# First version of a fused block: layernorm, diagonal attention, shared FFN and a sorted top-2 expert FFN with a pipelined tile loop over five engines

A Trainium2 kernel in raw Bass, reviewed for correctness before it was run.

## The reference

~~~python
import numpy as np
import jax
import jax.numpy as jnp
def _softmax(x, axis=-1):
    return jax.nn.softmax(x, axis=axis)
def _gelu(x):
    return jax.nn.gelu(x, approximate=True)
def _silu(x):
    return jax.nn.silu(x)
def _sigmoid(x):
    return jax.nn.sigmoid(x)
def _layernorm(x, axis=-1, eps=1e-05):
    m = jnp.mean(x, axis=axis, keepdims=True)
    v = jnp.var(x, axis=axis, keepdims=True)
    return (x - m) / jnp.sqrt(v + eps)
def _scatter_add(tgt, idx, src, axis=0):
    return tgt.at[idx].add(src)
def _segment_sum(src, seg, n):
    return jax.ops.segment_sum(src, seg, n)
kernel_name = 'mk_prb_d1_jaxref_r8_3d9be5'
def setup_inputs(seed: int=0):
    np.random.seed(seed)
    _w = jnp.asarray
    def _L0_attn_setup():
        import jax, jax.numpy as jnp
        import numpy as np
        HEADS = 16
        key = jax.random.key(seed)
        k1, k2, k3, k4 = jax.random.split(key, 4)
        C, T, E = (8, 512, 128)
        D = E // HEADS
        x = jax.random.normal(k1, (C, T, E), dtype=jnp.float32)
        Wq = jax.random.normal(k2, (D, D), dtype=jnp.float32) * (1.0 / np.sqrt(D))
        Wk = jax.random.normal(k3, (D, D), dtype=jnp.float32) * (1.0 / np.sqrt(D))
        Wv = jax.random.normal(k4, (D, D), dtype=jnp.float32) * (1.0 / np.sqrt(D))
        return {'x': x, 'Wq': Wq, 'Wk': Wk, 'Wv': Wv}
    _L0_attn_in = _L0_attn_setup()
    def _L0_ffn_setup():
        import jax, jax.numpy as jnp
        import numpy as np
        DIM = 128
        INTER = 176
        N_EXPERTS = 16
        TOPK = 2
        N_SHARED = 2
        SHARED_INTER = N_SHARED * INTER
        ROUTE_SCALE = 1.0
        key = jax.random.key(seed)
        ks = jax.random.split(key, 16)
        s = 0.02
        return {'x': jax.random.normal(ks[0], (2, 256, DIM), dtype=jnp.float32), 'gate_w': jax.random.normal(ks[1], (DIM, N_EXPERTS), dtype=jnp.float32) * s, 'gate_b': jnp.zeros((N_EXPERTS,), dtype=jnp.float32), 'w1': jax.random.normal(ks[2], (N_EXPERTS, DIM, INTER), dtype=jnp.float32) * s, 'b1': jnp.zeros((N_EXPERTS, INTER), dtype=jnp.float32), 'w3': jax.random.normal(ks[3], (N_EXPERTS, DIM, INTER), dtype=jnp.float32) * s, 'b3': jnp.zeros((N_EXPERTS, INTER), dtype=jnp.float32), 'w2': jax.random.normal(ks[4], (N_EXPERTS, INTER, DIM), dtype=jnp.float32) * s, 'b2': jnp.zeros((N_EXPERTS, DIM), dtype=jnp.float32), 'sw1': jax.random.normal(ks[5], (DIM, SHARED_INTER), dtype=jnp.float32) * s, 'sb1': jax.random.normal(ks[6], (SHARED_INTER,), dtype=jnp.float32) * s, 'sw3': jax.random.normal(ks[7], (DIM, SHARED_INTER), dtype=jnp.float32) * s, 'sb3': jax.random.normal(ks[8], (SHARED_INTER,), dtype=jnp.float32) * s, 'sw2': jax.random.normal(ks[9], (SHARED_INTER, DIM), dtype=jnp.float32) * s, 'sb2': jax.random.normal(ks[10], (DIM,), dtype=jnp.float32) * s}
    _L0_ffn_in = _L0_ffn_setup()
    _d = {'L0_attn_x': _L0_attn_in['x'], 'L0_attn_Wq': _L0_attn_in['Wq'], 'L0_attn_Wk': _L0_attn_in['Wk'], 'L0_attn_Wv': _L0_attn_in['Wv'], 'L0_ffn_gate_w': _L0_ffn_in['gate_w'], 'L0_ffn_gate_b': _L0_ffn_in['gate_b'], 'L0_ffn_w1': _L0_ffn_in['w1'], 'L0_ffn_b1': _L0_ffn_in['b1'], 'L0_ffn_w3': _L0_ffn_in['w3'], 'L0_ffn_b3': _L0_ffn_in['b3'], 'L0_ffn_w2': _L0_ffn_in['w2'], 'L0_ffn_b2': _L0_ffn_in['b2'], 'L0_ffn_sw1': _L0_ffn_in['sw1'], 'L0_ffn_sb1': _L0_ffn_in['sb1'], 'L0_ffn_sw3': _L0_ffn_in['sw3'], 'L0_ffn_sb3': _L0_ffn_in['sb3'], 'L0_ffn_sw2': _L0_ffn_in['sw2'], 'L0_ffn_sb2': _L0_ffn_in['sb2']}
    _x0 = _d['L0_attn_x']
    _d['L0_attn_x'] = jax.random.normal(jax.random.fold_in(jax.random.key(seed), 1), (16, 256, 128), dtype=_x0.dtype)
    del _x0
    return _d
def reference(L0_attn_x, L0_attn_Wq, L0_attn_Wk, L0_attn_Wv, L0_ffn_gate_w, L0_ffn_gate_b, L0_ffn_w1, L0_ffn_b1, L0_ffn_w3, L0_ffn_b3, L0_ffn_w2, L0_ffn_b2, L0_ffn_sw1, L0_ffn_sb1, L0_ffn_sw3, L0_ffn_sb3, L0_ffn_sw2, L0_ffn_sb2):
    def _L0_attn_ref(x, Wq, Wk, Wv):
        import jax, jax.numpy as jnp
        import numpy as np
        HEADS = 16
        C, T, E = x.shape
        H = HEADS
        D = E // H
        xr = x.reshape(C, T, H, D)
        q = jnp.einsum('cthd,ed->cthe', xr, Wq)
        k = jnp.einsum('cthd,ed->cthe', xr, Wk)
        v = jnp.einsum('cthd,ed->cthe', xr, Wv)
        diag_scores = jnp.einsum('cthd,cthd->cth', q, k) / jnp.sqrt(jnp.asarray(E, x.dtype))
        probs = jax.nn.softmax(diag_scores, axis=0)
        vsum = v.sum(axis=1)
        attn = probs[..., None] * vsum[:, None, :, :]
        return attn.reshape(C, T, E)
    def _L0_ffn_ref(x, gate_w, gate_b, w1, b1, w3, b3, w2, b2, sw1, sb1, sw3, sb3, sw2, sb2):
        import jax, jax.numpy as jnp
        import numpy as np
        DIM = 128
        INTER = 176
        N_EXPERTS = 16
        TOPK = 2
        N_SHARED = 2
        SHARED_INTER = N_SHARED * INTER
        ROUTE_SCALE = 1.0
        shape = x.shape
        xf = x.reshape(-1, DIM)
        logits = xf @ gate_w + gate_b
        scores = jax.nn.softmax(logits.astype(jnp.float32), axis=-1)
        top_vals, top_idx = jax.lax.top_k(scores, TOPK)
        weights = (top_vals * ROUTE_SCALE).astype(x.dtype)
        cw = (jax.nn.one_hot(top_idx, N_EXPERTS, dtype=x.dtype) * weights[..., None]).sum(axis=1)
        h = jnp.einsum('td,edh->teh', xf, w1) + b1
        g = jnp.einsum('td,edh->teh', xf, w3) + b3
        a = jax.nn.silu(h) * g
        y = jnp.einsum('teh,ehd,te->td', a, w2, cw) + cw @ b2
        z = jax.nn.silu(xf @ sw1 + sb1) * (xf @ sw3 + sb3) @ sw2 + sb2
        return (y + z).reshape(shape)
    x = L0_attn_x
    xn = _layernorm(x, axis=-1)
    x = x + _L0_attn_ref(xn, L0_attn_Wq, L0_attn_Wk, L0_attn_Wv) + _L0_ffn_ref(xn, L0_ffn_gate_w, L0_ffn_gate_b, L0_ffn_w1, L0_ffn_b1, L0_ffn_w3, L0_ffn_b3, L0_ffn_w2, L0_ffn_b2, L0_ffn_sw1, L0_ffn_sb1, L0_ffn_sw3, L0_ffn_sb3, L0_ffn_sw2, L0_ffn_sb2)
    return x
_drawn_inputs = setup_inputs
def setup_inputs(seed=0):
    import zlib
    import numpy as np
    out = dict(_drawn_inputs(seed))
    spreads = {'L0_ffn_gate_b': (0.0, 0.8),
     'L0_ffn_b1': (0.0, 0.8),
     'L0_ffn_b3': (0.0, 0.8),
     'L0_ffn_b2': (0.0, 0.8)}
    factors = {'L0_ffn_gate_w': 7.468,
     'L0_ffn_w1': 8.0,
     'L0_ffn_w3': 8.0,
     'L0_ffn_w2': 8.0,
     'L0_ffn_sw1': 8.0,
     'L0_ffn_sb1': 8.0,
     'L0_ffn_sw3': 8.0,
     'L0_ffn_sb3': 8.0,
     'L0_ffn_sw2': 8.0,
     'L0_ffn_sb2': 18.143}
    for name, (base, spread) in spreads.items():
        noise = np.random.default_rng([zlib.crc32(name.encode()), seed]).standard_normal(out[name].shape)
        drawn = base * np.exp(spread * noise) if base else spread * noise
        out[name] = jnp.asarray(drawn.astype(out[name].dtype))
    for name, factor in factors.items():
        out[name] = (out[name] * factor).astype(out[name].dtype)
    return out
~~~

## The kernel

A first version; none has passed the check yet.

The kernel computes the layernorm, the per-token diagonal attention and the shared FFN in groups of four token tiles. It then sorts each token's two expert picks into 80 expert-pure slots of 128 rows through a DRAM scatter. A software-pipelined loop runs the experts slot by slot, with gathered rows carrying their own destination row and weight, and scatters the weighted results to `ydram`. A last pass adds both expert rows to the residual and stores the output.

~~~python
import concourse.bass as bass
from concourse import mybir
from contextlib import ExitStack
ALU = mybir.AluOpType
ACT = mybir.ActivationFunctionType
AX = mybir.AxisListType
F32 = mybir.dt.float32
BF16 = mybir.dt.bfloat16
I32 = mybir.dt.int32
U32 = mybir.dt.uint32
P = 128
C, T = 16, 256
N = C * T
NT = N // P
GT = 4
NG = NT // GT
GW = GT * P
H, D = 16, 8
NE, F = 16, 176
FH = F // 2
F2 = 2 * F
SF = 352
SCH = [(0, 128), (128, 128), (256, 96)]
NB = len(SCH)
NS = 80
UN = 4
ROW = P + 2
EPS = 1e-5
BIG = 3.0e38
NBIAS = NE * (F2 + P)
K_ID, K_BLK, K_U, K_ONE = 0, 128, 256, 384
K_BO = 512
K_REV = K_BO + H
K_TILE = K_REV + NE
K_TOK = K_TILE + NS
K_PAD = K_TOK + NT
K_EPS = K_PAD + NS
KW = K_EPS + 2
NY = 2 * N + NS * P
class Chain:
    def __init__(self, eng, sem):
        self.eng, self.sem, self.base, self.n = eng, sem, 0, 0
    def did(self, ins):
        ins.then_inc(self.sem, 1)
        self.n += 1
    def sync(self, ins=None):
        if ins is not None:
            self.did(ins)
        self.eng.wait_ge(self.sem, self.base + self.n)
    def turn(self, start, it, per):
        self.base, self.n = start + it * per, 0
    def after(self, total):
        self.base, self.n = 0, total
def build(nc, d):
    ctx = ExitStack()
    with ctx:
        def sb(name, shape, dt=F32):
            return ctx.enter_context(nc.sbuf_tensor(name, shape, dt))
        def sem(name):
            return ctx.enter_context(nc.semaphore(name))
        xslot = nc.dram_tensor("xslot", (NS * P, ROW), F32).ap()
        ydram = nc.dram_tensor("ydram", (NY, P), F32).ap()
        bdram = nc.dram_tensor("bdram", (3, NBIAS), BF16).ap()
        kc = sb("kc", [P, KW])
        ubf = sb("ubf", [P, P], BF16)
        obf = sb("obf", [P, P], BF16)
        X = sb("X", [P, NT, P])
        XR = sb("XR", [P, NT, ROW])
        xnT = sb("xnT", [P, N])
        xns = sb("xns", [P, 2, GT, P])
        xTs = sb("xTs", [P, 2, GW])
        prod = sb("prod", [P, 2, GW])
        st = sb("st", [P, NT, 6])
        mv = sb("mv", [P, NT, 2])
        rstd = sb("rstd", [P, NT])
        xsum = sb("xsum", [P, C])
        wqk = sb("wqk", [P, 3, P])
        wbd = sb("wbd", [P, 3, P])
        mbd = sb("mbd", [P, P])
        gw = sb("gw", [P, NE])
        gb = sb("gb", [P, NE])
        sb2 = sb("sb2", [P, P])
        sw1 = sb("sw1", [P, SF])
        sw3 = sb("sw3", [P, SF])
        sw2 = sb("sw2", [P, NB, P])
        sbc = sb("sbc", [P, NB, 2])
        fw = sb("fw", [P, NS * ROW])
        fill = fw[:, :].rearrange("p (s r) -> p s r", r=ROW)
        w13 = fw[:, 0:NE * F2]
        w2 = fw[0:FH, NE * F2:NE * (F2 + 2 * P)]
        braw = sb("braw", [P, NBIAS // P])
        bres = sb("bres", [P, NBIAS // P])
        bprt = sb("bprt", [P, 3, NBIAS // P], BF16)
        bsp = sb("bsp", [3, NBIAS], BF16)
        Vb = sb("Vb", [P, C, P])
        lg = sb("lg", [P, NT, NE])
        ex = sb("ex", [P, NT, NE])
        sd = sb("sd", [P, C, 2 * H])
        pr = sb("pr", [P, C, 2 * H])
        at = sb("at", [P, 2, 2, P])
        eq = sb("eq", [P, NT, NE])
        lg2 = sb("lg2", [P, NT, NE])
        m1 = sb("m1", [P, NT, NE])
        m2 = sb("m2", [P, NT, NE])
        mbf = sb("mbf", [P, NT, NE], BF16)
        tj = sb("tj", [P, NE, NT])
        gj = sb("gj", [P, NE, NT])
        one = sb("one", [P, NE * NT])
        slot = sb("slot", [P, NT, NE])
        sm = sb("sm", [P, 8, NT])
        se = sb("se", [P, 8, NE])
        ntl = sb("ntl", [P, NE], I32)
        idx = sb("idx", [P, 2, NT], I32)
        ecmp = sb("ecmp", [1, NS, NE])
        emf = sb("emf", [1, NS])
        emi = sb("emi", [1, NS], I32)
        sS = sb("sS", [P, 2, NB, GW])
        sG = sb("sG", [P, 2, NB, GW])
        Qv = sG[:].rearrange("p b c w -> p (b c w)")[:, 0:C * P].rearrange("p (c e) -> p c e", c=C)
        yl = sS[:].rearrange("p b c w -> p (b c w)")[:, 0:4 * GW].rearrange("p (b k w) -> p b k w", b=2, k=2)
        ob = sS[:].rearrange("p b c w -> p (b c w)")[:, 4 * GW:6 * GW].rearrange("p (b w) -> p b w", b=2)
        RX = sb("RX", [P, UN, ROW])
        meta = sb("meta", [P, UN, 2])
        rxT = sb("rxT", [P, 2, P])
        sg = sb("sg", [P, 2, F])
        ra = sb("ra", [P, 2, F])
        raT = sb("raT", [FH, 2, 2 * P])
        yb = sb("yb", [P, UN, P])
        PS = ctx.enter_context(nc.psum_tensor("PS", [P, 8, 512], F32))
        MX, MX2, R1, R2, SUM, CW1, CW2 = range(7)
        NEX, TLF, PIN, BAS, OFF = range(5)
        ident = kc[:, K_ID:K_ID + P]
        rev_b = kc[:, K_REV:K_REV + NE].rearrange("p (a e) -> p a e", a=1).to_broadcast([P, NT, NE])
        def over_e(col):
            return col.rearrange("p (t a) -> p t a", a=1).to_broadcast([P, NT, NE])
        l_x = [sem(f"l_x{g}") for g in range(NG)]
        x_in = sem("x_in")
        l_kc, l_ws, l_sh, l_w13, l_w2, l_b = (sem(n) for n in ("l_kc", "l_ws", "l_sh", "l_w13", "l_w2", "l_b"))
        cd, ca, cp = sem("cd"), sem("ca"), sem("cp")
        k_bf, k_wbd, k_mbd, k_bprt = sem("k_bf"), sem("k_wbd"), sem("k_mbd"), sem("k_bprt")
        d_bst, d_bld, d_fill = sem("d_bst"), sem("d_bld"), sem("d_fill")
        s_var, s_std, s_xn, s_xr, s_tp, s_xt, s_xc = (sem(n) for n in ("s_var", "s_std", "s_xn", "s_xr", "s_tp", "s_xt", "s_xc"))
        s_y, s_pr, s_sc = sem("s_y"), sem("s_pr"), sem("s_sc")
        s_lg, s_dl, s_ds, s_exg, s_exa, s_q, s_v, s_vb = (sem(n) for n in ("s_lg", "s_dl", "s_ds", "s_exg", "s_exa", "s_q", "s_v", "s_vb"))
        s_m, s_rk, s_em, s_idx, s_cw = (sem(n) for n in ("s_m", "s_rk", "s_em", "s_idx", "s_cw"))
        s_up, s_sg, s_sm, s_z, s_za = (sem(n) for n in ("s_up", "s_sg", "s_sm", "s_z", "s_za"))
        s_at, s_ax, s_x2 = sem("s_at"), sem("s_ax"), sem("s_x2")
        d_sc = [sem("d_sc0"), sem("d_sc1")]
        d_rx = [sem(f"d_rx{u}") for u in range(UN)]
        d_y = [sem(f"d_y{u}") for u in range(UN)]
        r_meta, r_tp, r_xt, r_up, r_sg, r_a, r_at, r_att, r_dn, r_y = (
            sem(n) for n in ("r_meta", "r_tp", "r_xt", "r_up", "r_sg", "r_a", "r_at", "r_att", "r_dn", "r_y"))
        d_yl = [sem("d_yl0"), sem("d_yl1")]
        d_o = [sem("d_o0"), sem("d_o1")]
        s_f1, s_f2 = sem("s_f1"), sem("s_f2")
        x_v = d["x"].rearrange("(t p) e -> p t e", p=P)
        out_v = d["out"].rearrange("(t p) e -> p t e", p=P)
        y_v = ydram[0:2 * N, :].rearrange("(k t p) e -> k p t e", k=2, p=P)
        xs_v = xslot.rearrange("(s p) r -> s p r", p=P)
        def j_turn(j, u, ahead):
            return loop_it[0] + (u + ahead) // UN
        loop_it = [None]
        def steps(eng, run, chain=None, per=0):
            turns = (NS - 4) // UN
            for j in (-1, 0, 1):
                run(j, j, True)
            start = chain.n if chain else 0
            with eng.Fori(0, turns) as it:
                loop_it[0] = it
                if chain:
                    chain.turn(start, it, per)
                for u in range(2, 2 + UN):
                    run(it * UN + u, u, False)
            if chain:
                chain.after(start + turns * per)
            for j in range(2 + turns * UN, NS + 4):
                run(j, j, True)
        def has(j, fixed):
            return not fixed or 0 <= j < NS
        block = ctx.enter_context(nc.Block())
        @block.sync
        def _(sp):
            sp.dma_start(kc[:], d["kc"]).then_inc(l_kc, 16)
            for g in range(NG):
                sp.dma_start(X[:, g * GT:(g + 1) * GT, :], x_v[:, g * GT:(g + 1) * GT, :]).then_inc(l_x[g], 16)
                if g == 0:
                    sp.dma_start(wqk[:].rearrange("p a b -> p (a b)"), d["wqk"]).then_inc(l_ws, 16)
                    sp.dma_start(gw[:], d["gate_w"]).then_inc(l_ws, 16)
                    sp.dma_start(gb[:], d["gate_b"].to_broadcast([P, NE])).then_inc(l_ws, 16)
                    sp.dma_start(sb2[:], d["sb2"].to_broadcast([P, P])).then_inc(l_ws, 16)
                    sp.dma_start(braw[:], d["biases"]).then_inc(l_b, 16)
            sp.dma_start(sw1[:], d["sw1"]).then_inc(l_sh, 16)
            sp.dma_start(sw3[:], d["sw3"]).then_inc(l_sh, 16)
            sp.dma_start(sw2[:, 0:2, :], d["sw2"][0:256, :].rearrange("(c p) n -> p c n", p=P)).then_inc(l_sh, 16)
            sp.dma_start(sw2[0:96, 2, :], d["sw2"][256:SF, :]).then_inc(l_sh, 16)
            sp.dma_start(sbc[:, 0:2, :], d["sb_a"]).then_inc(l_sh, 16)
            sp.dma_start(sbc[0:96, 2:3, :], d["sb_b"]).then_inc(l_sh, 16)
            for g in range(NG):
                sp.wait_ge(l_x[g], 16)
                sp.sem_inc(x_in, 1)
            sp.wait_ge(d_fill, 16)
            sp.dma_start(w13, d["w13"]).then_inc(l_w13, 16)
            sp.dma_start(w2, d["w2"]).then_inc(l_w2, 16)
            sp.wait_ge(k_bprt, 1)
            for k in range(3):
                sp.dma_start(bdram[k].rearrange("(p w) -> p w", p=P), bprt[:, k, :]).then_inc(d_bst, 16)
            sp.wait_ge(d_bst, 48)
            sp.dma_start(bsp[:], bdram).then_inc(d_bld, 16)
            sp.wait_ge(d_sc[0], 16 * NT)
            sp.wait_ge(d_sc[1], 16 * NT)
            def load(j, u, turn):
                if turn is not None:
                    sp.wait_ge(r_tp, j - UN + 1)
                    sp.wait_ge(r_meta, j - UN + 1)
                sp.dma_start(RX[:, u, :], xs_v[j]).then_inc(d_rx[u], 16)
            for u in range(UN):
                load(u, u, None)
            with sp.Fori(0, NS // UN - 1) as it:
                for u in range(UN):
                    load((it + 1) * UN + u, u, it)
            for u in range(UN):
                sp.wait_ge(d_y[u], 16 * (NS // UN))
            def fetch(g, b, first):
                if not first:
                    sp.wait_ge(s_f2, g - 1)
                sp.dma_start(yl[:, b, 0, :].rearrange("p (t e) -> p t e", t=GT),
                             y_v[0][:, bass.ds(g * GT, GT), :]).then_inc(d_yl[b], 16)
                sp.dma_start(yl[:, b, 1, :].rearrange("p (t e) -> p t e", t=GT),
                             y_v[1][:, bass.ds(g * GT, GT), :]).then_inc(d_yl[b], 16)
            fetch(0, 0, True)
            fetch(1, 1, True)
            with sp.Fori(0, NG // 2 - 1) as it:
                for b in range(2):
                    fetch(it * 2 + 2 + b, b, False)
            for b in range(2):
                sp.wait_ge(d_o[b], 16 * (NG // 2))
        @block.gpsimd
        def _(pool):
            ch = Chain(pool, cp)
            pool.memset(one[:], 1.0)
            ch.did(pool.memset(fw[:, :], 0.0))
            pool.wait_ge(l_kc, 16)
            ch.sync()
            ch.did(pool.tensor_copy(fill[:, :, P:P + 1].bitcast(I32),
                                    kc[:, K_PAD:K_PAD + NS].bitcast(I32).rearrange("p (s a) -> p s a", a=1)))
            ch.did(pool.tensor_copy(XR[:, :, P:P + 1].bitcast(I32),
                                    kc[:, K_TOK:K_TOK + NT].bitcast(I32).rearrange("p (s a) -> p s a", a=1)))
            ch.sync()
            pool.dma_start(xslot.rearrange("(p s) r -> p (s r)", p=P),
                           fw[:, :]).then_inc(d_fill, 16)
            with pool.Fori(0, NG // 2) as it:
                for b in range(2):
                    g = it * 2 + b
                    pool.wait_ge(s_xn, g + 1)
                    pool.tensor_copy(XR[:, bass.ds(g * GT, GT), 0:P], xns[:, b]).then_inc(s_xr, 1)
                    pool.wait_ge(s_xt, 2 * g + 2)
                    pool.tensor_copy(xnT[:, bass.ds(g * GW, GW)], xTs[:, b]).then_inc(s_xc, 1)
            pool.tensor_tensor(Qv, xsum[:].rearrange("p (c a) -> p c a", a=1).to_broadcast([P, C, P]),
                               wbd[:, 2:3, :].to_broadcast([P, C, P]), ALU.mult).then_inc(s_q, 1)
            pool.tensor_tensor(X[:], X[:], sb2[:].rearrange("p (a e) -> p a e", a=1).to_broadcast([P, NT, P]),
                               ALU.add).then_inc(s_x2, 1)
            pool.wait_ge(d_fill, 16)
            pool.wait_ge(s_idx, 2)
            for k in range(2):
                pool.wait_ge(s_cw, k + 1)
                for t in range(NT):
                    pool.indirect_dma_start(xslot, bass.IndirectOffsetOnAxis(ap=idx[:, k, t:t + 1], axis=0),
                                            XR[:, t, :], None).then_inc(d_sc[k], 16)
            def run(j, u, fixed):
                if has(j + 1, fixed):
                    v = (u + 1) % UN
                    turn = (j + 1) // UN if fixed else None
                    pool.wait_ge(d_rx[v], 16 * (turn + 1) if fixed else j_turn(j, u, 1) * 16 + 16)
                    pool.wait_ge(r_y, max(j + 2 - UN, 0) if fixed else j + 2 - UN)
                    pool.tensor_copy(meta[:, v, :], RX[:, v, P:ROW]).then_inc(r_meta, 1)
                if has(j - 3, fixed):
                    v = (u - 3) % UN
                    pool.wait_ge(r_y, j - 2)
                    pool.wait_ge(r_meta, j - 2)
                    pool.indirect_dma_start(ydram, bass.IndirectOffsetOnAxis(ap=meta[:, v, 0:1].bitcast(I32), axis=0),
                                            yb[:, v, :], None).then_inc(d_y[v], 16)
            steps(pool, run)
            with pool.Fori(0, NG // 2) as it:
                for b in range(2):
                    g = it * 2 + b
                    pool.wait_ge(d_yl[b], it * 32 + 32)
                    pool.tensor_tensor(yl[:, b, 0, :], yl[:, b, 0, :], yl[:, b, 1, :], ALU.add).then_inc(s_f1, 1)
        @block.vector
        def _(dve):
            ch = Chain(dve, cd)
            dve.wait_ge(l_kc, 16)
            dve.tensor_copy(ubf[:], kc[:, K_U:K_U + P])
            dve.tensor_copy(obf[:], kc[:, K_ONE:K_ONE + P]).then_inc(k_bf, 1)
            with dve.Fori(0, NG) as g:
                dve.wait_ge(x_in, g + 1)
                for t in range(GT):
                    ins = dve.bn_stats(st[:, bass.ds(g * GT + t, 1), :].rearrange("p a s -> p (a s)"),
                                       X[:, bass.ds(g * GT + t, 1), :].rearrange("p a s -> p (a s)"))
                ch.turn(0, g, 1)
                ch.sync(ins)
                for t in range(GT):
                    ins = dve.bn_aggr(mv[:, bass.ds(g * GT + t, 1), :].rearrange("p a s -> p (a s)"),
                                      st[:, bass.ds(g * GT + t, 1), :].rearrange("p a s -> p (a s)"))
                ins.then_inc(s_var, 1)
            ch.after(NG)
            dve.wait_ge(l_ws, 64)
            dve.tensor_tensor(wbd[:], wqk[:], kc[:, K_BLK:K_BLK + P].rearrange("p (a b) -> p a b", a=1)
                              .to_broadcast([P, 3, P]), ALU.mult).then_inc(k_wbd, 1)
            dve.wait_ge(s_std, 1)
            ch.sync(dve.reciprocal(rstd[:], rstd[:]))
            def norm(g, b, first):
                if not first:
                    dve.wait_ge(s_tp, g - 1)
                    dve.wait_ge(s_xr, g - 1)
                for t in range(GT):
                    ins = dve.tensor_scalar(
                        xns[:, b, t, :], X[:, bass.ds(g * GT + t, 1), :].rearrange("p a s -> p (a s)"),
                        mv[:, bass.ds(g * GT + t, 1), 0:1].rearrange("p a s -> p (a s)"),
                        rstd[:, bass.ds(g * GT + t, 1)], ALU.subtract, ALU.mult)
                ins.then_inc(s_xn, 1)
            def products(g, b, first):
                dve.wait_ge(s_y, g + 1)
                if not first:
                    dve.wait_ge(s_sc, g - 1)
                dve.tensor_tensor(prod[:, b, :], PS[:, 2 + b, :], xTs[:, b, :], ALU.mult).then_inc(s_pr, 1)
            norm(0, 0, True)
            norm(1, 1, True)
            for b in range(2):
                norm(2 + b, b, False)
                products(b, b, True)
            with dve.Fori(1, NG // 2 - 1) as it:
                for b in range(2):
                    norm(it * 2 + 2 + b, b, False)
                    products(it * 2 + b, b, False)
            for b in range(2):
                products(NG - 2 + b, b, False)
            dve.wait_ge(s_sc, NG)
            psL = PS[:, 4, :].rearrange("p (t e) -> p t e", e=NE)
            psS = PS[:, 5, :].rearrange("p (c r) -> p c r", c=C)
            dve.tensor_tensor(lg[:], psL, gb[:].rearrange("p (a e) -> p a e", a=1).to_broadcast([P, NT, NE]),
                              ALU.add).then_inc(s_lg, 1)
            mxa = se[:, 6:8, :].rearrange("p a e -> p (a e)")
            ch.did(dve.tensor_reduce(mxa, psS.rearrange("p c r -> p r c"), AX.X, ALU.max))
            dve.wait_ge(s_lg, 1)
            ch.sync(dve.tensor_reduce(sm[:, MX, :], lg[:], AX.X, ALU.max))
            dve.tensor_tensor(ex[:], lg[:], over_e(sm[:, MX, :]), ALU.subtract).then_inc(s_dl, 1)
            dve.tensor_tensor(sd[:], psS, mxa.rearrange("p (a r) -> p a r", a=1).to_broadcast([P, C, 2 * H]),
                              ALU.subtract).then_inc(s_ds, 1)
            def pick(logits, mx, r, m):
                ch.sync(dve.tensor_tensor(eq[:], logits[:], over_e(sm[:, mx, :]), ALU.is_equal))
                ch.sync(dve.tensor_tensor(eq[:], eq[:], rev_b, ALU.mult))
                ch.sync(dve.tensor_reduce(sm[:, r, :], eq[:], AX.X, ALU.max))
                ch.sync(dve.tensor_tensor(m[:], over_e(sm[:, r, :]), rev_b, ALU.is_equal))
            pick(lg, MX, R1, m1)
            ch.sync(dve.scalar_tensor_tensor(out=lg2[:].rearrange("p t e -> p (t e)"), in0=m1[:].rearrange("p t e -> p (t e)"),
                                             scalar=-BIG, in1=lg[:].rearrange("p t e -> p (t e)"), op0=ALU.mult, op1=ALU.add))
            ch.sync(dve.tensor_reduce(sm[:, MX2, :], lg2[:], AX.X, ALU.max))
            pick(lg2, MX2, R2, m2)
            dve.tensor_tensor(mbf[:], m1[:], m2[:], ALU.add).then_inc(s_m, 1)
            dve.wait_ge(s_exg, 1)
            ch.did(dve.tensor_reduce(sm[:, SUM, :], ex[:], AX.X, ALU.add))
            ch.sync(dve.tensor_tensor(eq[:], ex[:], m2[:], ALU.mult))
            ch.did(dve.tensor_reduce(sm[:, CW2, :], eq[:], AX.X, ALU.add))
            ch.sync(dve.reciprocal(sm[:, CW1, :], sm[:, SUM, :]))
            ch.did(dve.tensor_tensor(sm[:, CW2, :], sm[:, CW2, :], sm[:, CW1, :], ALU.mult))
            dve.tensor_copy(XR[:, :, P + 1:P + 2], sm[:, CW1, :].rearrange("p (t a) -> p t a", a=1)).then_inc(s_cw, 1)
            dve.wait_ge(s_rk, 1)
            ch.sync(dve.tensor_copy(tj[:], PS[:, 7, :].rearrange("p (t e) -> p e t", e=NE)))
            tjf, gjf = tj[:].rearrange("p e t -> p (e t)"), gj[:].rearrange("p e t -> p (e t)")
            ch.did(dve.tensor_tensor_scan(gjf, one[:], tjf, 0.0, ALU.mult, ALU.add))
            ch.sync(dve.tensor_reduce(se[:, NEX, :], tj[:], AX.X, ALU.add))
            ch.did(dve.tensor_tensor(gj[:], gj[:], tj[:], ALU.subtract))
            ch.sync(dve.tensor_scalar(ntl[:], se[:, NEX, :], 127.0, None, ALU.add))
            ch.sync(dve.tensor_scalar(ntl[:], ntl[:], 7, None, ALU.arith_shift_right))
            ch.sync(dve.tensor_copy(se[:, TLF, :], ntl[:]))
            ch.sync(dve.tensor_tensor_scan(se[:, PIN, :], one[:, 0:NE], se[:, TLF, :], 0.0, ALU.mult, ALU.add))
            ch.sync(dve.tensor_tensor(se[:, BAS, :], se[:, PIN, :], se[:, TLF, :], ALU.subtract))
            ch.sync(dve.scalar_tensor_tensor(out=se[:, OFF, :], in0=se[:, BAS, :], scalar=float(P),
                                             in1=gj[:, :, 0], op0=ALU.mult, op1=ALU.subtract))
            ch.sync(dve.tensor_tensor(slot[:], gj[:].rearrange("p e t -> p t e"),
                                      se[:, OFF:OFF + 1, :].to_broadcast([P, NT, NE]), ALU.add))
            ch.sync(dve.tensor_tensor(slot[:], slot[:], PS[:, 6, :].rearrange("p (t e) -> p t e", e=NE), ALU.add))
            ch.did(dve.tensor_tensor(eq[:], slot[:], m1[:], ALU.mult))
            ch.sync(dve.tensor_tensor(lg2[:], slot[:], m2[:], ALU.mult))
            ch.did(dve.tensor_reduce(sm[:, R1, :], eq[:], AX.X, ALU.add))
            ch.sync(dve.tensor_reduce(sm[:, R2, :], lg2[:], AX.X, ALU.add))
            dve.tensor_copy(idx[:, 0, :], sm[:, R1, :]).then_inc(s_idx, 1)
            dve.tensor_copy(idx[:, 1, :], sm[:, R2, :]).then_inc(s_idx, 1)
            ch.sync(dve.tensor_tensor(
                ecmp[:], kc[0:1, K_TILE:K_TILE + NS].rearrange("p (s a) -> p s a", a=1).to_broadcast([1, NS, NE]),
                se[0:1, PIN:PIN + 1, :].to_broadcast([1, NS, NE]), ALU.is_ge))
            ch.sync(dve.tensor_reduce(emf[:], ecmp[:], AX.X, ALU.add))
            dve.tensor_scalar(emi[:], emf[:], float(NE - 1), None, ALU.min).then_inc(s_em, 1)
            dve.wait_ge(l_b, 16)
            ch.sync(dve.tensor_copy(bprt[:, 0, :], braw[:]))
            ch.sync(dve.tensor_tensor(bres[:], braw[:], bprt[:, 0, :], ALU.subtract))
            ch.sync(dve.tensor_copy(bprt[:, 1, :], bres[:]))
            ch.sync(dve.tensor_tensor(bres[:], bres[:], bprt[:, 1, :], ALU.subtract))
            dve.tensor_copy(bprt[:, 2, :], bres[:]).then_inc(k_bprt, 1)
            def gated(g, b):
                for c, (_, m) in enumerate(SCH):
                    dve.wait_ge(s_sg, 2 * (g * NB + c) + 2)
                    dve.tensor_tensor(sS[0:m, b, c, :], sS[0:m, b, c, :], sG[0:m, b, c, :], ALU.mult).then_inc(s_sm, 1)
            def add_z(g, b):
                dve.wait_ge(s_z, g + 1)
                v = X[:, bass.ds(g * GT, GT), :].rearrange("p t e -> p (t e)")
                dve.tensor_tensor(v, PS[:, 4 + b, :], v, ALU.add).then_inc(s_za, 1)
            gated(0, 0)
            gated(1, 1)
            dve.wait_ge(s_x2, 1)
            add_z(0, 0)
            add_z(1, 1)
            dve.wait_ge(d_sc[0], 16 * NT)
            rowno = XR[:, :, P:P + 1].bitcast(I32)
            ch.did(dve.tensor_scalar(rowno, rowno, N, None, ALU.add))
            dve.wait_ge(cd, ch.n)
            dve.tensor_copy(XR[:, :, P + 1:P + 2], sm[:, CW2, :].rearrange("p (t a) -> p t a", a=1)).then_inc(s_cw, 1)
            dve.wait_ge(s_exa, 1)
            asum = se[:, 4:6, :].rearrange("p a e -> p (a e)")
            ch.sync(dve.tensor_reduce(asum, pr[:].rearrange("p c r -> p r c"), AX.X, ALU.add))
            ch.sync(dve.reciprocal(asum, asum))
            ch.sync(dve.tensor_tensor(pr[:], pr[:], asum.rearrange("p (a r) -> p a r", a=1).to_broadcast([P, C, 2 * H]), ALU.mult))
            dve.wait_ge(s_vb, C // GT)
            dve.wait_ge(s_za, 2)
            start = ch.n
            with dve.Fori(0, C) as c:
                ch.turn(start, c, 2)
                prv = pr[:, bass.ds(c, 1), :].rearrange("p a (b h) -> p (a b) h", b=2).rearrange(
                    "p b (h a) -> p b h a", a=1).to_broadcast([P, 2, H, D])
                vbv = Vb[:, bass.ds(c, 1), :].rearrange("p a (h e) -> p a h e", h=H).to_broadcast([P, 2, H, D])
                ch.sync(dve.tensor_tensor(at[:, 0].rearrange("p b (h e) -> p b h e", h=H), prv, vbv, ALU.mult))
                xv = X[:, bass.ds(c * 2, 2), :]
                ch.sync(dve.tensor_tensor(xv, xv, at[:, 0], ALU.add))
            ch.after(start + 2 * C)
            with dve.Fori(1, NG // 2) as it:
                for b in range(2):
                    gated(it * 2 + b, b)
                for b in range(2):
                    add_z(it * 2 + b, b)
            def run(j, u, fixed):
                if has(j - 0, fixed):
                    b = u % 2
                    dve.wait_ge(r_sg, j + 1)
                    dve.wait_ge(r_at, max(j - 1, 0) if fixed else j - 1)
                    dve.tensor_tensor(ra[:, b, :], sg[:, b, :], PS[:, 2 + b, F:F2], ALU.mult).then_inc(r_a, 1)
                if has(j - 2, fixed):
                    b, v = u % 2, (u - 2) % UN
                    dve.wait_ge(r_dn, j - 1)
                    dve.wait_ge(r_meta, j - 1)
                    if not fixed:
                        dve.wait_ge(d_y[v], j_turn(j, u, -2) * 16)
                    elif j - 2 >= UN:
                        dve.wait_ge(d_y[v], 16 * ((j - 2) // UN))
                    dve.tensor_scalar(yb[:, v, :], PS[:, 6 + b, 0:P], meta[:, v, 1:2], None, ALU.mult).then_inc(r_y, 1)
            steps(dve, run)
            with dve.Fori(0, NG // 2) as it:
                for b in range(2):
                    g = it * 2 + b
                    dve.wait_ge(s_f1, g + 1)
                    dve.wait_ge(d_o[b], it * 16)
                    dve.tensor_tensor(ob[:, b, :], yl[:, b, 0, :],
                                      X[:, bass.ds(g * GT, GT), :].rearrange("p t e -> p (t e)"), ALU.add).then_inc(s_f2, 1)
        @block.scalar
        def _(act):
            act.wait_ge(s_var, NG)
            act.wait_ge(l_kc, 16)
            act.activation(rstd[:], mv[:, :, 1:2].rearrange("p t a -> p (t a)"), ACT.Sqrt,
                           bias=kc[:, K_EPS:K_EPS + 1]).then_inc(s_std, 1)
            act.wait_ge(k_mbd, 1)
            act.activation(mbd[:], PS[:, 6, 0:P], ACT.Copy).then_inc(k_mbd, 1)
            def out_xt(g, b, first):
                act.wait_ge(s_tp, g + 1)
                if not first:
                    act.wait_ge(s_y, g - 1)
                    act.wait_ge(s_pr, g - 1)
                    act.wait_ge(s_xc, g - 1)
                for k in range(2):
                    act.activation(xTs[:, b, k * T:(k + 1) * T], PS[:, b, k * T:(k + 1) * T], ACT.Copy,
                                   accum_out=xsum[:, bass.ds(g * 2 + k, 1)]).then_inc(s_xt, 1)
            out_xt(0, 0, True)
            out_xt(1, 1, True)
            with act.Fori(1, NG // 2) as it:
                for b in range(2):
                    out_xt(it * 2 + b, b, False)
            act.wait_ge(s_dl, 1)
            act.activation(ex[:].rearrange("p t e -> p (t e)"), ex[:].rearrange("p t e -> p (t e)"), ACT.Exp).then_inc(s_exg, 1)
            act.wait_ge(s_ds, 1)
            act.activation(pr[:].rearrange("p c r -> p (c r)"), sd[:].rearrange("p c r -> p (c r)"), ACT.Exp,
                           scale=float(P) ** -0.5).then_inc(s_exa, 1)
            for q, bank in enumerate((6, 7, 4, 5)):
                act.wait_ge(s_v, q + 1)
                act.activation(Vb[:, GT * q:GT * q + GT, :].rearrange("p c e -> p (c e)"), PS[:, bank, :],
                               ACT.Copy).then_inc(s_vb, 1)
            def gates(g, b, first):
                for c, (_, m) in enumerate(SCH):
                    k = c % 2 if b == 0 else (c + 1) % 2
                    act.wait_ge(s_up, g * NB + c + 1)
                    if not first:
                        act.wait_ge(s_z, g - 1)
                    act.activation(sS[0:m, b, c, :], PS[0:m, k, :], ACT.Silu, bias=sbc[0:m, c, 0:1]).then_inc(s_sg, 1)
                    act.activation(sG[0:m, b, c, :], PS[0:m, 2 + k, :], ACT.Identity, bias=sbc[0:m, c, 1:2]).then_inc(s_sg, 1)
            act.wait_ge(l_sh, 96)
            gates(0, 0, True)
            gates(1, 1, True)
            with act.Fori(1, NG // 2) as it:
                for b in range(2):
                    gates(it * 2 + b, b, False)
            def run(j, u, fixed):
                if has(j + 1, fixed):
                    b = (u + 1) % 2
                    act.wait_ge(r_tp, j + 2)
                    act.wait_ge(r_up, max(j, 0) if fixed else j)
                    act.activation(rxT[:, b, :], PS[:, b, 0:P], ACT.Copy).then_inc(r_xt, 1)
                if has(j, fixed):
                    b = u % 2
                    act.wait_ge(r_up, j + 1)
                    act.wait_ge(r_a, max(j - 1, 0) if fixed else j - 1)
                    act.activation(sg[:, b, :], PS[:, 2 + b, 0:F], ACT.Silu).then_inc(r_sg, 1)
                if has(j - 1, fixed):
                    b = (u - 1) % 2
                    act.wait_ge(r_at, j)
                    act.wait_ge(r_dn, max(j - 2, 0) if fixed else j - 2)
                    act.activation(raT[:, b, :], PS[0:FH, 4 + b, 0:2 * P], ACT.Copy).then_inc(r_att, 1)
            steps(act, run)
            with act.Fori(0, NG // 2) as it:
                for b in range(2):
                    g = it * 2 + b
                    act.wait_ge(s_f2, g + 1)
                    act.dma_start(out_v[:, bass.ds(g * GT, GT), :], ob[:, b, :].rearrange("p (t e) -> p t e", t=GT)).then_inc(d_o[b], 16)
        @block.tensor
        def _(pe):
            pe.wait_ge(k_wbd, 1)
            pe.matmul(PS[:, 6, 0:P], wbd[:, 0, :], wbd[:, 1, :], start=True, stop=True).then_inc(k_mbd, 1)
            pe.wait_ge(l_ws, 64)
            pe.wait_ge(k_mbd, 2)
            def turn(g, b, first):
                pe.wait_ge(s_xn, g + 1)
                if not first:
                    pe.wait_ge(s_xt, 2 * g - 2)
                for t in range(GT):
                    ins = pe.transpose(PS[:, b, t * P:(t + 1) * P], xns[:, b, t, :], ident)
                ins.then_inc(s_tp, 1)
            def project(g, b, first):
                pe.wait_ge(s_xt, 2 * g + 2)
                if not first:
                    pe.wait_ge(s_pr, g - 1)
                for t in range(GT):
                    pe.matmul(PS[:, 4, bass.ds((g * GT + t) * NE, NE)], xTs[:, b, t * P:(t + 1) * P], gw[:],
                              start=True, stop=True)
                pe.matmul(PS[:, 2 + b, :], mbd[:], xTs[:, b, :], start=True, stop=True).then_inc(s_y, 1)
            def scores(g, b):
                pe.wait_ge(s_pr, g + 1)
                for t in range(GT):
                    ins = pe.matmul(PS[:, 5, bass.ds((g * GT + t) * H, H)], prod[:, b, t * P:(t + 1) * P],
                                    kc[:, K_BO:K_BO + H], start=True, stop=True)
                ins.then_inc(s_sc, 1)
            def groups(it, first):
                for b in range(2):
                    turn(it * 2 + b, b, first)
                for b in range(2):
                    project(it * 2 + b, b, first)
                for b in range(2):
                    scores(it * 2 + b, b)
            groups(0, True)
            with pe.Fori(1, NG // 2) as it:
                groups(it, False)
            pe.wait_ge(s_q, 1)
            for q, bank in enumerate((6, 7, 4, 5)):
                if bank == 4:
                    pe.wait_ge(s_lg, 1)
                    pe.wait_ge(s_ds, 1)
                pe.matmul(PS[:, bank, :], kc[:, K_ONE:K_ONE + P], Qv[:, GT * q:GT * q + GT, :].rearrange("p c e -> p (c e)"),
                          start=True, stop=True).then_inc(s_v, 1)
            def up(g, b, first):
                for c, (f, m) in enumerate(SCH):
                    k = c % 2 if b == 0 else (c + 1) % 2
                    n = g * NB + c
                    if not (first and b == 0 and c < 2):
                        pe.wait_ge(s_sg, 2 * n - 2)
                    xv = xnT[:, bass.ds(g * GW, GW)]
                    pe.matmul(PS[0:m, k, :], sw1[:, f:f + m], xv, start=True, stop=True)
                    pe.matmul(PS[0:m, 2 + k, :], sw3[:, f:f + m], xv, start=True, stop=True).then_inc(s_up, 1)
            def down(g, b, first):
                pe.wait_ge(s_sm, g * NB + NB)
                if not first:
                    pe.wait_ge(s_za, g - 1)
                for t in range(GT):
                    for c, (_, m) in enumerate(SCH):
                        ins = pe.matmul(PS[:, 4 + b, t * P:(t + 1) * P], sS[0:m, b, c, t * P:(t + 1) * P],
                                        sw2[0:m, c, :], start=(c == 0), stop=(c == NB - 1))
                ins.then_inc(s_z, 1)
            pe.wait_ge(s_xc, NG)
            pe.wait_ge(l_sh, 96)
            up(0, 0, True)
            up(1, 1, True)
            pe.wait_ge(k_bf, 1)
            pe.wait_ge(s_m, 1)
            pe.wait_ge(s_vb, C // GT)
            mk = mbf[:].rearrange("p t e -> p (t e)")
            pe.matmul(PS[:, 6, :], ubf[:], mk, start=True, stop=True)
            pe.matmul(PS[:, 7, :], obf[:], mk, start=True, stop=True).then_inc(s_rk, 1)
            down(0, 0, True)
            down(1, 1, True)
            with pe.Fori(1, NG // 2) as it:
                for b in range(2):
                    up(it * 2 + b, b, False)
                for b in range(2):
                    down(it * 2 + b, b, False)
            pe.wait_ge(l_w13, 16)
            pe.wait_ge(l_w2, 16)
            pe.wait_ge(d_bld, 16)
            pe.wait_ge(s_em, 1)
            pe.wait_ge(s_sg, 2 * NG * NB)
            pe.wait_ge(s_za, NG)
            def expert(j):
                if isinstance(j, int):
                    return pe.value_load(emi[0:1, j:j + 1], min_val=0, max_val=NE - 1)
                return pe.value_load(emi[0:1, bass.ds(j, 1)], min_val=0, max_val=NE - 1)
            def run(j, u, fixed):
                if has(j + 1, fixed):
                    b, v = (u + 1) % 2, (u + 1) % UN
                    pe.wait_ge(d_rx[v], 16 * ((j + 1) // UN + 1) if fixed else j_turn(j, u, 1) * 16 + 16)
                    pe.wait_ge(r_xt, max(j, 0) if fixed else j)
                    pe.transpose(PS[:, b, 0:P], RX[:, v, 0:P], ident).then_inc(r_tp, 1)
                if has(j, fixed):
                    b = u % 2
                    e = expert(j)
                    pe.wait_ge(r_xt, j + 1)
                    pe.wait_ge(r_a, max(j - 1, 0) if fixed else j - 1)
                    pe.matmul(PS[:, 2 + b, 0:F2], obf[0:3, :], bsp[:, bass.ds(e * F2, F2)], start=True, stop=False)
                    pe.matmul(PS[:, 2 + b, 0:F2], rxT[:, b, :], w13[:, bass.ds(e * F2, F2)], start=False,
                              stop=True).then_inc(r_up, 1)
                if has(j - 1, fixed):
                    b = (u - 1) % 2
                    pe.wait_ge(r_a, j)
                    pe.wait_ge(r_att, max(j - 2, 0) if fixed else j - 2)
                    pe.transpose(PS[0:FH, 4 + b, 0:P], ra[:, b, 0:FH], ident)
                    pe.transpose(PS[0:FH, 4 + b, P:2 * P], ra[:, b, FH:F], ident).then_inc(r_at, 1)
                if has(j - 2, fixed):
                    b = u % 2
                    e = expert(j - 2)
                    pe.wait_ge(r_att, j - 1)
                    pe.wait_ge(r_y, max(j - 3, 0) if fixed else j - 3)
                    pe.matmul(PS[:, 6 + b, 0:P], obf[0:3, :], bsp[:, bass.ds(e * P + NE * F2, P)], start=True, stop=False)
                    for k in range(2):
                        ins = pe.matmul(PS[:, 6 + b, 0:P], raT[:, b, k * P:(k + 1) * P],
                                        w2[:, bass.ds(e * 2 * P + k * P, P)], start=False, stop=(k == 1))
                    ins.then_inc(r_dn, 1)
            steps(pe, run)
def constants():
    import numpy as np
    k = np.zeros((P, KW), np.float32)
    i, j = np.arange(P)[:, None], np.arange(P)[None, :]
    k[:, K_ID:K_ID + P] = i == j
    k[:, K_BLK:K_BLK + P] = i // D == j // D
    k[:, K_U:K_U + P] = i < j
    k[:, K_ONE:K_ONE + P] = 1
    k[:, K_BO:K_BO + H] = i // D == np.arange(H)[None, :]
    k[:, K_REV:K_REV + NE] = NE - np.arange(NE)
    k[:, K_TILE:K_TILE + NS] = np.arange(NS)
    kb = k.view(np.int32)
    kb[:, K_TOK:K_TOK + NT] = i + P * np.arange(NT)[None, :]
    kb[:, K_PAD:K_PAD + NS] = 2 * N + i * NS + np.arange(NS)[None, :]
    k[:, K_EPS] = EPS
    return k
def arrays_of(inp):
    import numpy as np
    a = {n: np.asarray(v) for n, v in inp.items()}
    f = "L0_ffn_"
    w13 = np.concatenate([a[f + "w1"], a[f + "w3"]], axis=2)
    b13 = np.concatenate([a[f + "b1"], a[f + "b3"]], axis=1)
    r = {
        "x": a["L0_attn_x"].reshape(N, P),
        "kc": constants(),
        "wqk": np.concatenate([np.tile(a["L0_attn_Wq"], (H, H)), np.tile(a["L0_attn_Wk"], (H, H)),
                               np.tile(a["L0_attn_Wv"].T, (H, H))], axis=1),
        "gate_w": a[f + "gate_w"], "gate_b": a[f + "gate_b"].reshape(1, NE),
        "sb2": a[f + "sb2"].reshape(1, P),
        "biases": np.concatenate([b13.reshape(-1), a[f + "b2"].reshape(-1)]).reshape(P, NBIAS // P),
        "sw1": a[f + "sw1"], "sw3": a[f + "sw3"], "sw2": a[f + "sw2"],
        "sb_a": np.stack([a[f + "sb1"][:256].reshape(2, P).T, a[f + "sb3"][:256].reshape(2, P).T], axis=2),
        "sb_b": np.stack([a[f + "sb1"][256:], a[f + "sb3"][256:]], axis=1)[:, None, :],
        "w13": w13.transpose(1, 0, 2).reshape(P, NE * F2),
        "w2": a[f + "w2"].reshape(NE, 2, FH, P).transpose(2, 0, 1, 3).reshape(FH, NE * 2 * P),
    }
    return {n: np.ascontiguousarray(v) for n, v in r.items()}
def program(arrays):
    import concourse.bacc as bacc
    nc = bacc.Bacc("TRN2", target_bir_lowering=False, num_devices=1)
    d = {n: nc.dram_tensor(f"in_{n}", v.shape, mybir.dt.from_np(v.dtype), kind="ExternalInput").ap()
         for n, v in arrays.items()}
    d["out"] = nc.dram_tensor("out_0", (N, P), F32, kind="ExternalOutput").ap()
    build(nc, d)
    return nc
def kernel(**inputs):
    from concourse.bass_utils import run_bass_kernel_spmd
    arrays = arrays_of(inputs)
    nc = program(arrays)
    r = run_bass_kernel_spmd(nc, [{f"in_{n}": v for n, v in arrays.items()}], core_ids=[0])
    return r.results[0]["out_0"].reshape(C, T, P)
~~~

## The check

The check is the build for the chip, then a run in the instruction-level simulator with its race detector on. The run must end, and the outputs must be finite and agree with the reference within bounds. The ways it can end:

A. it passes
B. a data race: two accesses to the same memory (SBUF, PSUM or DRAM) that nothing orders, a PSUM bank conflict among them
C. a semaphore race: a wait that different increments can meet, or an increment or clear that is not ordered with a wait and can change what the wait sees
D. deadlock or hang: instructions wait on each other for ever, whether the build finds the cycle, the simulator stops, or the run times out
E. NaN or inf turns up in an output or on the way
F. wrong values: finite, but they differ from the reference by more than the check allows
G. a read of memory that was never written or still holds another tile's data, or an access out of bounds
H. the build refuses the kernel: no space, an operand or instruction that the hardware rules do not allow, or a check of the builder such as low-precision accumulation
I. the chip stops the program with an error

## The review, before the run

**Space.** The SBUF tensors add up to about 210.9 KB per partition against about 212,800 usable bytes, which is tight but fits. PSUM is one 8-bank tensor. About 80 semaphores are used.

**Front half, found safe**
- `xns`, `xTs` and `prod` are double-buffered. Each reuse waits for group g-2: `s_tp`/`s_xr` >= g-1, `s_y`/`s_pr`/`s_xc` >= g-1, `s_sc` >= g-1.
- Banks 0–1 wait `s_xt` >= 2g-2 and banks 2–3 wait `s_pr`. Banks 4–5 are handed over by `s_lg`, `s_ds` and `s_vb`, and banks 6–7 by `k_mbd`, `s_vb` and `s_em`.
- `up` alternates banks by n%2 and waits `s_sg` >= 2n-2, which is correct across both values of b.
- `Qv` lies in `sG`, and the first gate write follows `s_up`, which follows the V matmuls. `yl` and `ob` lie in `sS` and are filled only after all `d_y`.
- `w13` and `w2` overwrite `fw` only after `d_fill`.
- The last `XR` copies reach the scatter through `s_xc` -> PE -> `s_rk` -> `s_idx`.
- The DVE chain counts agree: `cd` is 8 after the stats loop, then start+2c+1 and start+2c+2 in the attention loop.
- Routing arithmetic holds. At most 79 slots are used, ranks are exclusive, and pad rows get unique destinations and weight 0.
- The bias split and the `w2` layout match the reference.

**Expert loop, PE, ACT and DVE.** `steps` runs j = -1, 0, 1 fixed, j = 2..77 in the Fori loop, and 78..83 fixed. These engines use j+1, j, j-1 and j-2, so the loop starts at tile 0 or later. Their parity and reuse waits check out.

**Expert loop, Pool: least trusted.** Pool alone uses a lag of three, `if has(j - 3, fixed)`, and two things break.

1. *Slot collision.* With UN = 4, `(u + 1) % UN` equals `(u - 3) % UN`. Run j first overwrites `meta[:, v, :]` with tile j+1, then scatters tile j-3 with `meta[:, v, 0:1]` from the same slot.
   - The wait before the copy, `r_y >= j + 2 - UN`, protects only DVE's weight read.
   - The wait before the scatter, `r_meta >= j - 2`, covers tile j-3's old copy. The copy just issued would need `r_meta >= j + 2`.
   - The indirect DMA therefore reads indices that a Pool copy is writing, with nothing ordering them. The Trainium skill's GPSIMD Engine Reference says consecutive Pool instructions are not a barrier. The kernel waits for its own Pool copies elsewhere, for example `ch.sync()` before the fill DMA.
   - Even if the two were ordered, tile j-3 would land on tile j+1's rows.

2. *A tile -1.* Inside the Fori loop `has` is always true. At j = 2 Pool scatters tile -1.
   - It waits only for `r_y >= 0` and `r_meta >= 0`, reads the never-written `yb[:, 3, :]`, and takes its indices from `meta[:, 3]`, which was issued one instruction earlier.
   - It adds an extra 16 to `d_y[3]`, so DVE's later `d_y[3]` guards and SP's final `16 * (NS // UN)` wait can pass one scatter early.
   - DVE's write of `yb[:, 3]` for tile 3 waits only for `d_y[3] >= 0`, so it is unordered with that DMA's read.

If the run went on, the rows of tiles 0–2 in `ydram` would never be written.

**Which failure comes first.** The first faulty instruction is the scatter at j = 2. It has an unordered read of `meta[:, 3]`, which the race detector should report. The same instruction also reads unwritten `yb`, so a never-written or NaN report is the main rival. No wait cycle appears. The scatters into `xslot` touch distinct rows.

**Chances:** A 1%, B 62%, C 4%, D 2%, E 11%, F 3%, G 12%, H 4%, I 1%.

Forecast: B.

## The result

The version read memory that it had not written, or went out of bounds.

~~~text
RuntimeError: Attempt to read data for sbuf tensor yb (id: 64) accessed memory that's uninitialized
~~~

## The repair

A later version passed the same check. Against the failing version:

~~~diff
--- before.py
+++ after.py
@@ -23,7 +23,7 @@
 SCH = [(0, 128), (128, 128), (256, 96)]
 NB = len(SCH)
 NS = 80
-UN = 4
+UN = 8
 ROW = P + 2
 EPS = 1e-5
 BIG = 3.0e38
@@ -121,9 +121,10 @@
         ob = sS[:].rearrange("p b c w -> p (b c w)")[:, 4 * GW:6 * GW].rearrange("p (b w) -> p b w", b=2)
         RX = sb("RX", [P, UN, ROW])
         meta = sb("meta", [P, UN, 2])
-        rxT = sb("rxT", [P, 2, P])
-        sg = sb("sg", [P, 2, F])
-        ra = sb("ra", [P, 2, F])
+        xTs_w = xTs[:].rearrange("p b w -> p (b w)")
+        rxT = xTs_w[:, 0:2 * P].rearrange("p (b w) -> p b w", b=2)
+        sg = xTs_w[:, 2 * P:2 * P + 2 * F].rearrange("p (b w) -> p b w", b=2)
+        ra = xTs_w[:, 2 * P + 2 * F:2 * P + 4 * F].rearrange("p (b w) -> p b w", b=2)
         raT = sb("raT", [FH, 2, 2 * P])
         yb = sb("yb", [P, UN, P])
         PS = ctx.enter_context(nc.psum_tensor("PS", [P, 8, 512], F32))
@@ -162,18 +163,18 @@
         loop_it = [None]
         def steps(eng, run, chain=None, per=0):
             turns = (NS - 4) // UN
-            for j in (-1, 0, 1):
+            for j in range(-1, 3):
                 run(j, j, True)
             start = chain.n if chain else 0
             with eng.Fori(0, turns) as it:
                 loop_it[0] = it
                 if chain:
                     chain.turn(start, it, per)
-                for u in range(2, 2 + UN):
+                for u in range(3, 3 + UN):
                     run(it * UN + u, u, False)
             if chain:
                 chain.after(start + turns * per)
-            for j in range(2 + turns * UN, NS + 4):
+            for j in range(3 + turns * UN, NS + 4):
                 run(j, j, True)
         def has(j, fixed):
             return not fixed or 0 <= j < NS
@@ -271,7 +272,7 @@
                     v = (u + 1) % UN
                     turn = (j + 1) // UN if fixed else None
                     pool.wait_ge(d_rx[v], 16 * (turn + 1) if fixed else j_turn(j, u, 1) * 16 + 16)
-                    pool.wait_ge(r_y, max(j + 2 - UN, 0) if fixed else j + 2 - UN)
+                    pool.wait_ge(d_y[v], 16 * turn if fixed else j_turn(j, u, 1) * 16)
                     pool.tensor_copy(meta[:, v, :], RX[:, v, P:ROW]).then_inc(r_meta, 1)
                 if has(j - 3, fixed):
                     v = (u - 3) % UN
~~~

## Which parts matter

Each of these was run through the same check:

- only the part of the repair at lines 26 to 26 (from `UN = 4`) of the failing version: was refused by the build ("AssertionError: ran out of SBUF while allocating tensor yb (dt.float32[128, 8, 128]); need 4096B, have 1824B (base=227520, top=229344) /   line 698, in kernel: nc = program(arrays) /   line 693, in program: build(nc, d)")
- only the part of the repair at lines 172 to 172 (from `for u in range(2, 2 + UN):`) of the failing version: deadlocked ("DeadlockException: Deadlock detected! / simulate(): machine quiescent with 6 timeline(s) still parked — deadlock: /   core 0 I-1142: parked on SemWait { wait: SyncWait { sync_type: semaphore, id: 170, ant_name: Some("r_sg"), wait_mode: sem_ge_reg, wait_value: None, wait_reg: Some("DVE_tmp_1138") }, receive_overhead_ns: 11 }")
- the repair without its part at lines 26 to 26 (from `UN = 4`) of the failing version: deadlocked ("DeadlockException: Deadlock detected! / simulate(): machine quiescent with 6 timeline(s) still parked — deadlock: /   core 0 I-1425: parked on SemWait { wait: SyncWait { sync_type: semaphore, id: 167, ant_name: Some("r_tp"), wait_mode: sem_ge_reg, wait_value: None, wait_reg: Some("Activation_tmp_1421") }, receive_overhead_ns: 4 }")
- the repair without its part at lines 124 to 126 (from `rxT = sb("rxT", [P, 2, P])`) of the failing version: was refused by the build ("AssertionError: ran out of SBUF while allocating tensor yb (dt.float32[128, 8, 128]); need 4096B, have 1824B (base=227520, top=229344) /   line 698, in kernel: nc = program(arrays) /   line 693, in program: build(nc, d)")
- the repair without its part at lines 165 to 165 (from `for j in (-1, 0, 1):`) of the failing version: deadlocked ("DeadlockException: Deadlock detected! / simulate(): machine quiescent with 5 timeline(s) still parked — deadlock: /   core 0 I-1262: parked on SemWait { wait: SyncWait { sync_type: semaphore, id: 178, ant_name: Some("r_sg"), wait_mode: sem_ge_reg, wait_value: None, wait_reg: Some("DVE_tmp_1258") }, receive_overhead_ns: 11 }")
- the repair without its part at lines 172 to 172 (from `for u in range(2, 2 + UN):`) of the failing version: read memory that it had not written, or went out of bounds ("RuntimeError: Attempt to read data for sbuf tensor meta (id: 59) accessed memory that's uninitialized")

## Why

**The fault.** `steps` is shared by four engines. It runs j = -1, 0, 1 with `fixed` true, then loops with `for u in range(2, 2 + UN):` and `fixed` false. Inside the loop, `return not fixed or 0 <= j < NS` makes `has` true for every j. PE, ACT and DVE lag by at most two tiles, so starting at j = 2 gives them tile 0 or later. Pool lags by three through `if has(j - 3, fixed):`, so j = 2 makes it scatter tile -1.

**How the message comes about.** At it = 0, u = 2:

- The slot is (2 - 3) % 4 = 3.
- `pool.wait_ge(r_y, j - 2)` and `pool.wait_ge(r_meta, j - 2)` both ask for 0, so neither holds the scatter back.
- The indirect DMA reads `yb[:, v, :]` at slot 3.
- DVE first writes that slot at j = 5, for tile 3. That write itself waits for `r_meta` >= 4, the increment of the Pool copy issued just ahead of the scatter.

So the DMA reads unwritten `yb`, as the tool says.

**The cure.** The schedule starts one step later: prologue `range(-1, 3)`, loop `range(3, 3 + UN)`, epilogue from `3 + turns * UN`. The first looped scatter is then tile 0. The run without the loop line confirms this. It starts at j = 2 again, and (2 - 3) % 8 = 7 is a `meta` slot nothing has written, which is the tensor that run names. This removes a bogus scatter and does not merely silence the check.

The prologue and loop lines belong together. With the loop moved but the prologue left, j = 2 runs nowhere:

- After j = 1, r_tp = r_xt = 3 and r_sg = 2.
- At j = 3, ACT's first wait asks r_tp >= 5.
- PE's transpose at j = 3 brings r_tp to 4. PE then waits r_xt >= 4, which ACT gives only after its own wait. The fifth r_tp would come at j = 4, behind PE's wait.
- DVE at j = 3 waits r_sg >= 4, while ACT, held at the head of its j = 3, has left it at 2 and would bring it only to 3 there. Both runs of this kind print DVE parked on `r_sg`.

The epilogue line keeps the counts right. No run omits it alone.

**The second fault.** With UN = 4, `(u + 1) % UN` equals `(u - 3) % UN`. Pool overwrites the `meta` slot with tile j+1 and then scatters tile j-3 from it. The failing run stopped before a real tile's scatter could show this. `UN = 8` puts the two slots four apart.

The new `d_y[v]` wait holds the overwrite until the earlier scatter from that slot is complete, and it needs the larger UN. With UN = 4, the copy at j = 3 waits for `d_y[0]` >= 16. The scatter of tile 0 that supplies it stands later in Pool's same run. Pool waits on itself, and the printed ACT wait on `r_tp` fits an engine starved downstream.

**Space only.** Placing `rxT`, `sg` and `ra` in `xTs` frees 3,840 bytes per partition. Without it the build refuses UN = 8 (`need 4096B, have 1824B`). It has nothing to do with the read itself.

**Not settled.**
- The three schedule lines alone, with UN = 4 and the old `r_y` wait: not run. By the code they remove the reported read and leave the slot collision.
- The repair without the `d_y[v]` line: not run, so whether the check needs it is open.
- Whether the race detector would have reported the `meta` pair.

## On a chip

Yes: by the code, the extra scatter would send whatever bytes lie in `yb` slot 3 to rows taken from `meta[:, 3]`. Where the copy has landed, those are tile 3's real rows, which the slot collision then leaves uncorrected. Nothing was run on a chip.

## The review in hindsight

The review found the cause and chose another letter. It named the tile -1 scatter at j = 2, `has` being always true, the waits for 0 and "the never-written `yb[:, 3, :]`".

The step that went wrong is: "It has an unordered read of `meta[:, 3]`, which the race detector should report." Both faults sit in one instruction, and the review ranked the race first. The run does not refute that the read is unordered; what lacked support was the assumption that the detector would flag a Pool copy followed by a Pool-issued indirect DMA, and would do so before the data read was refused.

The unwritten read needed no such assumption. DVE's first write of slot 3 is at j = 5 and waits for `r_meta` >= 4, the increment of the copy directly ahead of the scatter. The review already had the waits for 0 and the unwritten slot, so G deserved more than 12%.

The slot collision was a real second fault, and the repair treats it.

## What to carry to other kernels

When one prologue, loop and epilogue serve several engines, take the largest lag of any stage and check that the first looped trip works on tile 0 or later there; a guard that is off inside the loop hides a negative tile. For each ring, compare the slot written with the slot still to be read in the same trip: a lead of 1 and a lag of 3 collide in four slots. Move prologue, loop start and epilogue together, since here moving the loop start without the prologue deadlocked, and moving the prologue and epilogue without the loop start left an unwritten read. When one instruction shows both an unwritten read and a suspected race, weigh the one that follows from counts alone more heavily.
